# A change to a kernel

A Trainium2 kernel in raw Bass. Each change is traced through the code before it is run; then its result is given, and at the end why.

## The inputs

From the reference program:

~~~python
kernel_name = 'mk_seq_postln_d1_jaxref_r8_1ed4a5'
~~~

The reference program's inputs, by name, type and shape:

~~~text
L0_attn_u: float32 [32, 256, 128]
L0_attn_a_params: float32 [64]
L0_attn_B_w: float32 [128, 128]
L0_attn_C_w: float32 [128, 128]
L0_attn_D: float32 [128]
L0_ffn_router_w: float32 [128, 8]
L0_ffn_router_b: float32 [8]
L0_ffn_sw1: float32 [128, 256]
L0_ffn_sb1: float32 [256]
L0_ffn_sw2: float32 [256, 128]
L0_ffn_sb2: float32 [128]
L0_ffn_rw1: float32 [8, 128, 256]
L0_ffn_rb1: float32 [8, 256]
L0_ffn_rw2: float32 [8, 256, 128]
L0_ffn_rb2: float32 [8, 128]
~~~

## The kernel

This version passes the check below. Parts that the changes do not touch are left out, as marked.

~~~python
from contextlib import ExitStack
import numpy as np
import concourse.bass as bass
from concourse import mybir
F32 = mybir.dt.float32
BF16 = mybir.dt.bfloat16
I32 = mybir.dt.int32
U32 = mybir.dt.uint32
ALU = mybir.AluOpType
ACT = mybir.ActivationFunctionType
AX = mybir.AxisListType.X
P = 128
SEQ = 256
NSEQ = 32
T = NSEQ * SEQ
GT = 512
NG = T // GT
TPG = GT // P
SPG = GT // SEQ
NT = T // P
E = 8
HB = 2
HID = HB * P
PT = 2 * TPG
NP = NG // 2
PAIRS = [(a, b) for a in range(E) for b in range(a + 1, E)]
NB = len(PAIRS)
BLK = 128
NBLK = (T + NB * (BLK - 1)) // BLK
CAP = T + BLK
NULL = NB * CAP
ROW = 260
X_AT, S_AT, P_AT, I_AT = 0, P, 2 * P, 2 * P + 2
WROW = HID + HB
M9 = E + 1
EPS = 1e-5
TAB = 10 + 8 * 5
LAG = 6
DW, DZ, BATCH = 8, 16, 4
SMALL, BIG = 9, 2 + 2 * E + 2 * PT
def shape_constants():
    n = np.arange(P)
    p = np.arange(P)
    k = np.where(p <= 64, p, p - 64)
    im = p > 64
    edge = (p == 0) | (p == 64)
    ang = 2 * np.pi * np.outer(n, k) / P
    cos, sin = np.cos(ang), np.sin(ang)
    sin[:, edge] = 0
    to_basis = np.where(im, -sin, cos)
    to_turned = np.where(im, -cos, -sin)
    to_turned[:, edge] = 0
    m = np.where(edge, 1.0, 2.0)
    from_basis = np.where(im, -sin, cos) * m / P
    from_turned = np.where(im, -cos, -sin) * m / P
    from_turned[:, edge] = 0
    omega = np.zeros((P, P))
    omega[:63] = -2 * np.sin(2 * np.pi * np.outer(np.arange(1, 64), k) / P)
    omega[:, edge] = 0
    key = 2.0 ** (E - 1 - np.arange(E))
    codes = np.array([key[a] + key[b] for a, b in PAIRS])
    words = np.array([a * E + b for a, b in PAIRS])
    start = np.arange(NB) * CAP
    step = np.zeros((P, 3))
    step[:NB, 0] = start
    step[:NB, 1] = np.append(np.diff(words), 0)
    upto = np.zeros((P, NB))
    upto[:NB] = np.triu(np.ones((NB, NB)))
    blocks = np.tile(np.arange(NBLK), (P, 1))
    null = np.full((P, 1), NULL * 64 + words[-1])
    parts = {"ident": np.eye(P), "omega": omega, "to_basis": to_basis, "to_turned": to_turned,
             "from_basis": from_basis, "from_turned": from_turned,
             "before": np.triu(np.ones((P, P)), 1),
             "key": np.tile(key, (P, 1)), "codes": np.tile(codes, (P, 1)), "start": np.tile(start, (P, 1)),
             "step": step, "upto": upto, "blocks": blocks, "first": blocks * 64 * BLK + words[0], "null": null}
    where, at = {}, 0
    for name, part in parts.items():
        where[name] = (at, at + part.shape[1])
        at += part.shape[1]
    consts = np.concatenate(list(parts.values()), axis=1).astype(np.float32)
    pads = np.zeros((BLK, ROW), np.float32)
    pads[:, I_AT] = np.full(BLK, T, np.int32).view(np.float32)
    return consts, pads, where
def build(nc, consts, pads, u, a_params, B_w, C_w, D, router_w, router_b, sw1, sb1, sw2, sb2, rw1, rb1, rw2, rb2, out):
    where = shape_constants()[2]
    NCONST = where["null"][1]
    x_d = u.rearrange("b s d -> (b s) d").rearrange("(g t p) d -> g p t d", p=P, t=TPG)
    out_d = out.rearrange("b s d -> (b s) d")
    rows_d = nc.dram_tensor("slot_rows", (NULL + BLK + 1, ROW), F32).ap()
    pairs_d = nc.dram_tensor("pair_weights", (E * E, P, 2, WROW), F32).ap()
    with ExitStack() as ctx:
        def sb(name, shape, dt=F32):
            return ctx.enter_context(nc.sbuf_tensor(name, shape, dt))
        def sem(name):
            return ctx.enter_context(nc.semaphore(name))
        def sems(name, n):
            return [sem(f"{name}{i}") for i in range(n)]
        bank = [ctx.enter_context(nc.psum_tensor(f"bank{i}", [P, 512], F32)) for i in range(8)]
        ps_xT, ps_x1T, ps_b1, ps_b2, ps_r, ps_misc, ps_sh, ps_sy = bank
        ps_lg = ps_misc[:, 0:PT * E]
        ps_rank = ps_misc[:, PT * E:PT * E + (PT + 1) * NB]
        ps_w9T = ps_misc[0:PT * M9, PT * E + (PT + 1) * NB:PT * E + (PT + 1) * NB + P]
        ps_t, ps_h, ps_y = bank[0:2], (bank[2:4], bank[4:6]), bank[6:8]
        cst = sb("cst", [P, NCONST])
        def const(name):
            return cst[:, where[name][0]:where[name][1]]
        ident = const("ident")
# ... lines 108 to 123 left out
        before = sb("before", [P, P], BF16)
# ... lines 125 to 138 left out
        pay = sb("pay", [P, NT, ROW])
# ... lines 140 to 160 left out
        chosen = [sb(f"chosen{i}", [P, PT + 1, NB], BF16) for i in range(2)]
        rank = sb("rank", [P, PT, NB])
        hrank = sb("hrank", [P, PT, NB])
        carry = sb("carry", [P, 2, NB])
        slots = sb("slots", [P, PT])
        sidx = sb("sidx", [P, NT], U32)
        bt = sb("bt", [NB, 6])
        bti = sb("bti", [NB, 2], I32)
        bcmp = sb("bcmp", [NB, NBLK])
        bword = sb("bword", [1, NBLK])
        btab = sb("btab", [1, NBLK], I32)
        pad_at = sb("pad_at", [1, NB], I32)
        wb = [sb(f"wb{i}", [P, 2, WROW]) for i in range(DW)]
        xt = [sb(f"xt{i}", [P, P]) for i in range(2)]
        hid = [sb(f"hid{i}", [P, 2, HB, P]) for i in range(2)]
# ... lines 176 to 180 left out
        small_in, w_in, null_in = sem("small_in"), sem("w_in"), sem("null_in")
        set_pe, set_act, set_dve, set_pool, tab = (sem(n) for n in ("set_pe", "set_act", "set_dve", "set_pool", "tab"))
        x_in = sems("x_in", 4)
        xT_ps, uT_sb, b_ps, z_sb, run_sb, rot_sb, r_ps = (
            sem(n) for n in ("xT_ps", "uT_sb", "b_ps", "z_sb", "run_sb", "rot_sb", "r_ps"))
        stats, aggr, mv_sb, pow_sb, rstd_sb, x1_sb, x1T_ps, x1T_sb = (
            sem(n) for n in ("stats", "aggr", "mv_sb", "pow_sb", "rstd_sb", "x1_sb", "x1T_ps", "x1T_sb"))
        lg_ps, lg_sb, lgs_sb, ex_sb, route, bins_sb, w9_sb, w9T_ps, w9T_sb, meta_sb = (
            sem(n) for n in ("lg_ps", "lg_sb", "lgs_sb", "ex_sb", "route", "bins_sb", "w9_sb", "w9T_ps", "w9T_sb", "meta_sb"))
        rank_ps, rank_sb, hrank_sb, slots_sb, slot_sb = (
            sem(n) for n in ("rank_ps", "rank_sb", "hrank_sb", "slots_sb", "slot_sb"))
        sh_ps, sh_sb, sy_ps, xs_sb, scattered = (sem(n) for n in ("sh_ps", "sh_sb", "sy_ps", "xs_sb", "scattered"))
        pad_sb, table, tab_pe, tab_sb, tab_step, pads_in = (
            sem(n) for n in ("pad_sb", "table", "tab_pe", "tab_sb", "tab_step", "pads_in"))
        xs_in, wb_in, pair_in = sems("xs_in", DW), sems("wb_in", DW), sem("pair_in")
        xsT_ps, xt_sb, h_ps, h_sb, y_ps, z1_sb, y_sb, st_sb, ag_sb, mvb_sb, rstdb_sb, yo_sb = (
            sem(n) for n in ("xsT_ps", "xt_sb", "h_ps", "h_sb", "y_ps", "z1_sb", "y_sb", "st_sb", "ag_sb", "mvb_sb",
                             "rstdb_sb", "yo_sb"))
        y_out = sems("y_out", DZ)
        block = ctx.enter_context(nc.Block())
        def group(i, lag):
            return i - lag if 0 <= i - lag < NG else None
        def reused(eng, s, count):
            if count > 0:
                eng.wait_ge(s, count)
        STEPS = range(-1, NG + LAG + 1)
        def row(n):
            return pay[:, n % NT, :]
        def word(eng, n):
            return eng.value_load(btab[0:1, n:n + 1], min_val=0, max_val=NULL * 64 + 63)
        @block.sync
        def _(sp):
            small = [(cst[:, :], consts), (bw[:, :], B_w), (cw[:, :], C_w),
                     (apar[:, :], a_params.rearrange("(p o) -> p o", o=1)),
                     (dcol[:, :], D.rearrange("(p o) -> p o", o=1)),
                     (rw[:, :], router_w), (rbias[:, :], router_b.partition_broadcast(P)),
# ... lines 217 to 219 left out
            def load(g):
                reused(sp, xT_ps, g - 3)
                sp.dma_start(xg[g % 4][:, :, :], x_d[g]).then_inc(x_in[g % 4], 16)
            for dst, src in small:
                sp.dma_start(dst, src).then_inc(small_in, 16)
            for g in range(4):
                load(g)
# ... lines 227 to 231 left out
            for dst, src in big:
                sp.dma_start(dst, src).then_inc(w_in, 16)
            sp.wait_ge(set_pool, 1)
            for t in range(PT):
                sp.dma_start(rb9[t * M9:t * M9 + E, t, :], rb2).then_inc(w_in, 16)
                sp.dma_start(rb9[t * M9 + E:(t + 1) * M9, t, :], sb2.rearrange("(o d) -> o d", o=1)).then_inc(w_in, 16)
            sp.dma_start(rows_d[NULL:NULL + BLK, :], pads).then_inc(null_in, 16)
            sp.wait_ge(w_in, BIG * 16)
            sp.wait_ge(set_act, 4)
            for g in range(4, NG):
                load(g)
                a = g - 4
                if a < E - 1:
                    mine = pairs_d[a * E + a + 1:(a + 1) * E].rearrange("n p k c -> p n k c")
                    sp.dma_start(mine[:, :, 0, :], wall[:, a:a + 1, :].to_broadcast([P, E - 1 - a, WROW])).then_inc(pair_in, 16)
                    sp.dma_start(mine[:, :, 1, :], wall[:, a + 1:E, :]).then_inc(pair_in, 16)
            sp.wait_ge(pad_sb, 1)
            for e in range(NB // 2):
                at = sp.value_load(pad_at[0:1, e:e + 1], min_val=e * CAP, max_val=(e + 1) * CAP - BLK)
                sp.dma_start(rows_d[bass.ds(at, BLK), :], pads).then_inc(pads_in, 16)
            def fetch_weights(n, at):
                reused(sp, h_sb, 2 * (n - DW + 1))
                sp.dma_start(wb[n % DW][:, :, :], pairs_d[bass.ds(at & (E * E - 1), 1)]
                             .rearrange("o p k c -> (o p) k c")).then_inc(wb_in[n % DW], 16)
            def fetch_rows(n, at):
                if n >= NT:
                    sp.wait_ge(y_out[(n - NT) % DZ], ((n - NT) // DZ + 1) * 16)
                sp.dma_start(row(n), rows_d[bass.ds(at >> 6, BLK), :]).then_inc(xs_in[n % DW], 16)
            sp.wait_ge(table, 1)
            sp.wait_ge(pair_in, 2 * (E - 1) * 16)
            for n in range(DW):
                fetch_weights(n, word(sp, n))
            sp.wait_ge(scattered, NT * 16)
            sp.wait_ge(pads_in, NB * 16)
            sp.wait_ge(null_in, 16)
            for n in range(DW):
                fetch_rows(n, word(sp, n))
            for n in range(DW, NBLK):
                at = word(sp, n)
                fetch_weights(n, at)
                fetch_rows(n, at)
            for q in range(DZ):
                sp.wait_ge(y_out[q], len(range(q, NBLK, DZ)) * 16)
        @block.tensor
        def _(pe):
            mm = pe.matmul
            pe.wait_ge(small_in, SMALL * 16)
            mm(ps_b1[:, 0:1], const("omega")[0:63, :], apar[0:63, :], start=True, stop=True).then_inc(set_pe, 1)
            mm(ps_b2[:, 0:P], bw[:, :], const("to_basis"), start=True, stop=True)
            mm(ps_b2[:, P:2 * P], bw[:, :], const("to_turned"), start=True, stop=True)
            pe.transpose(ps_b2[:, 2 * P:3 * P], cw[:, :], ident).then_inc(set_pe, 1)
            pe.wait_ge(set_act, 1)
            mm(ps_x1T[:, 0:P], const("from_basis"), cwT[:, :], start=True, stop=True)
            mm(ps_x1T[:, P:2 * P], const("from_turned"), cwT[:, :], start=True, stop=True).then_inc(set_pe, 1)
            pe.transpose(ps_misc[:, 0:(E + 1) * HB], b1r[:, :], ident[0:(E + 1) * HB, 0:(E + 1) * HB]).then_inc(set_pe, 1)
            def inputs(g):
                pe.wait_ge(x_in[g % 4], g // 4 * 16 + 16)
                reused(pe, uT_sb, g)
                for t in range(TPG):
                    last = pe.transpose(ps_xT[:, t * P:(t + 1) * P], xg[g % 4][:, t, :], ident)
                last.then_inc(xT_ps, 1)
            def to_state(g):
                pe.wait_ge(uT_sb, g + 1)
                if g == 0:
                    pe.wait_ge(set_act, 2)
                    pe.wait_ge(tab, 2)
                reused(pe, z_sb, g)
                mm(ps_b1[:, :], g1T[:, :], uT[g % 2][:, :], start=True, stop=True)
                mm(ps_b2[:, :], g2T[:, :], uT[g % 2][:, :], start=True, stop=True).then_inc(b_ps, 1)
            def from_state(g):
                pe.wait_ge(rot_sb, g + 1)
                if g == 0:
                    pe.wait_ge(set_act, 3)
                    pe.wait_ge(set_dve, 1)
                reused(pe, x1_sb, g)
                for t in range(TPG):
                    c = slice(t * P, (t + 1) * P)
                    mm(ps_r[:, c], hc[g % 2][:, c], m1T[:, :], start=True, stop=False)
                    mm(ps_r[:, c], hs[g % 2][:, c], m2T[:, :], start=False, stop=False)
                    last = mm(ps_r[:, c], uT[g % 2][:, c], skip[:, :], start=False, stop=True)
                last.then_inc(r_ps, 1)
            def turned_rows(g):
                pe.wait_ge(x1_sb, g + 1)
                if g == 0:
                    pe.wait_ge(set_act, 3)
                reused(pe, x1T_sb, g)
                for t in range(TPG):
                    last = pe.transpose(ps_x1T[:, t * P:(t + 1) * P], pay[:, g * TPG + t, X_AT:X_AT + P], ident)
                last.then_inc(x1T_ps, 1)
            def logits(g):
                pe.wait_ge(x1T_sb, g + 1)
                if g == 0:
                    pe.wait_ge(set_act, 4)
                if g % 2 == 0:
                    reused(pe, lg_sb, g // 2)
                else:
                    reused(pe, w9T_sb, g // 2)
                for t in range(TPG):
                    at = (g % 2 * TPG + t) * E
                    last = mm(ps_lg[:, at:at + E], x1T[:, (g * TPG + t) * P:(g * TPG + t + 1) * P], rw[:, :],
                              start=True, stop=True)
                last.then_inc(lg_ps, 1)
            def ranks(j):
                pe.wait_ge(bins_sb, j + 1)
                c = chosen[j % 2]
                mm(ps_rank, before[:, :], c[:, :, :].rearrange("p t e -> p (t e)"), start=True, stop=False)
                for t in range(PT):
                    last = mm(ps_rank[:, (t + 1) * NB:(PT + 1) * NB].rearrange("p (t e) -> p t e", e=NB), allones[:, :],
                              c[:, t, :].unsqueeze(1).to_broadcast([P, PT - t, NB]), start=False, stop=t == PT - 1)
                last.then_inc(rank_ps, 1)
            def turned_weights(j):
                pe.wait_ge(w9_sb, j + 1)
                pe.wait_ge(rank_sb, j + 1)
                pe.transpose(ps_w9T, w9[:, :, :].rearrange("p t e -> p (t e)"), ident).then_inc(w9T_ps, 1)
            def shared_first(v):
                if v == 0:
                    pe.wait_ge(w_in, BIG * 16)
                reused(pe, sh_sb, v)
                for b in range(HB):
                    last = mm(ps_sh[:, b * 2 * P:(b + 1) * 2 * P], s1[:, b * P:(b + 1) * P], x1T[:, v * 2 * P:(v + 1) * 2 * P],
                              start=True, stop=True)
                last.then_inc(sh_ps, 1)
            def shared_second(v):
                g, j = v // 2, v // 4
                pe.wait_ge(sh_sb, v + 1)
                pe.wait_ge(w9T_sb, j + 1)
                if v % 2 == 0:
                    reused(pe, xs_sb, g)
                for t in range(2):
                    o = ps_sy[:, (v % 2 * 2 + t) * P:(v % 2 * 2 + t + 1) * P]
                    for b in range(HB):
                        mm(o, hsb[v % 2][:, b, t * P:(t + 1) * P], s2[:, b, :], start=b == 0, stop=False)
                    last = mm(o, w9T[j % 2][:, :], rb9[:, v % 4 * 2 + t, :], start=False, stop=True)
                last.then_inc(sy_ps, 1)
            for i in STEPS:
                s = group(i, LAG)
                if group(i, 0) is not None:
                    to_state(i)
                if s is not None:
                    shared_first(2 * s)
                if group(i, 1) is not None:
                    from_state(i - 1)
                if group(i, -1) is not None:
                    inputs(i + 1)
                if s is not None:
                    if s % 2 == 0:
                        turned_weights(s // 2)
                    if s == NG - 1:
                        pe.transpose(ps_xT[0:NB, 0:P], carry[:, NP % 2, :], ident).then_inc(tab_pe, 1)
                    shared_first(2 * s + 1)
                    if s == NG - 1:
                        pe.wait_ge(tab_sb, 1)
                        mm(ps_xT[0:NB, P:P + 1], const("upto")[0:NB, :], bt[:, 1:2], start=True, stop=True).then_inc(tab_pe, 1)
                    shared_second(2 * s)
                    if s == NG - 1:
                        pe.wait_ge(tab_sb, 2)
                        mm(ps_xT[0:1, 2 * P:2 * P + NBLK], bt[:, 3:4], bcmp[:, :], start=True, stop=True).then_inc(tab_pe, 1)
                if group(i, 3) is not None:
                    logits(i - 3)
                if i % 2 and group(i, 5) is not None:
                    ranks((i - 5) // 2)
                if s is not None:
                    shared_second(2 * s + 1)
                if group(i, 2) is not None:
                    turned_rows(i - 2)
            pe.wait_ge(z_sb, NG)
            pe.wait_ge(x1_sb, NG)
            pe.wait_ge(x1T_sb, NG)
            pe.wait_ge(sh_sb, 2 * NG)
            pe.wait_ge(xs_sb, NG)
            pe.wait_ge(table, 1)
            def turn(n):
                pe.wait_ge(xs_in[n % DW], n // DW * 16 + 16)
                reused(pe, xt_sb, n - 1)
                pe.transpose(ps_t[n % 2][:, 0:P], row(n)[:, X_AT:X_AT + P], ident).then_inc(xsT_ps, 1)
            def first_layer(n):
                v = n % 2
                pe.wait_ge(wb_in[n % DW], (n // DW + 1) * 16)
                pe.wait_ge(xt_sb, n + 1)
                reused(pe, h_sb, 2 * (n - 1))
                for k in range(2):
                    for b in range(HB):
                        last = mm(ps_h[v][k][:, b * P:(b + 1) * P], wb[n % DW][:, k, b * P:(b + 1) * P], xt[v][:, :], start=True, stop=True)
                    last.then_inc(h_ps, 1)
            def second_layer(n, experts):
                v = n % 2
                reused(pe, y_sb, n - 1)
                for k in range(2):
                    pe.wait_ge(h_sb, 2 * n + k + 1)
                    for b in range(HB):
                        w = w2all[:, bass.ds(experts[k], 1), b, :].rearrange("p o d -> p (o d)")
                        last = mm(ps_y[v][:, k * P:(k + 1) * P], hid[v][:, k, b, :], w, start=b == 0, stop=b == HB - 1)
                last.then_inc(y_ps, 1)
# ... lines 425 to 436 left out
        def _(pool):
            pool.memset(rb9[:, :, :], 0.0).then_inc(set_pool, 1)
            pool.memset(half[:, :], -0.5)
            pool.iota(pay[:, :, I_AT:I_AT + 1].bitcast(I32), pattern=[[P, NT], [1, 1]], base=0,
                      channel_multiplier=1).then_inc(set_pool, 1)
            pool.memset(pay[:, :, I_AT + 1:ROW], 0.0).then_inc(set_pool, 1)
            def inverse_root(g):
                v = g % 2
                pool.wait_ge(mv_sb, g + 1)
                reused(pool, x1_sb, g - 1)
                if g == 0:
                    pool.wait_ge(set_pool, 3)
                pool.tensor_tensor(rstd[v][:, :], ve[v][:, :], half[:, :], ALU.pow).then_inc(pow_sb, 1)
                pool.wait_ge(pow_sb, g + 1)
                pool.tensor_tensor(nbias[v][:, :], nm[v][:, :], rstd[v][:, :], ALU.mult).then_inc(rstd_sb, 1)
            def scatter(g):
                pool.wait_ge(slot_sb, g // 2 + 1)
                pool.wait_ge(meta_sb, g // 2 + 1)
                pool.wait_ge(xs_sb, g + 1)
                for t in range(g * TPG, (g + 1) * TPG):
                    pool.indirect_dma_start(rows_d, bass.IndirectOffsetOnAxis(ap=sidx[:, t:t + 1], axis=0),
                                            pay[:, t, :], None).then_inc(scattered, 16)
            for i in STEPS:
                if group(i, LAG + 1) is not None:
                    scatter(i - LAG - 1)
                if group(i, 1) is not None:
                    inverse_root(i - 1)
            def inverse_roots(m):
                pool.wait_ge(mvb_sb, m + 1)
                reused(pool, yo_sb, BATCH * (m - 3))
                k = min(BATCH, NBLK - BATCH * m)
                pool.tensor_tensor(rstdb[m % 4][:, 0:k], veb[m % 2][:, 0:k], half[:, 0:k], ALU.pow).then_inc(rstdb_sb, 1)
            def put(n):
                pool.wait_ge(yo_sb, n + 1)
                pool.indirect_dma_start(out_d, bass.IndirectOffsetOnAxis(ap=row(n)[:, I_AT:I_AT + 1].bitcast(U32), axis=0),
                                        z[n % DZ], None, bounds_check=T - 1, oob_is_err=False).then_inc(y_out[n % DZ], 16)
            inverse_roots(0)
            for n in range(NBLK):
                put(n)
                if n % BATCH == BATCH - 2 and n + 2 < NBLK:
                    inverse_roots(n // BATCH + 1)
        @block.scalar
        def _(act):
# ... lines 480 to 489 left out
            def input_columns(g):
                act.wait_ge(xT_ps, g + 1)
                reused(act, r_ps, g - 1)
                act.copy(uT[g % 2][:, :], ps_xT[:, :]).then_inc(uT_sb, 1)
            def row_columns(g):
                act.wait_ge(x1T_ps, g + 1)
                act.copy(x1T[:, g * GT:(g + 1) * GT], ps_x1T[:, :]).then_inc(x1T_sb, 1)
            def normalise(g):
                act.wait_ge(rstd_sb, g + 1)
                for t in range(TPG):
                    last = act.activation(pay[:, g * TPG + t, X_AT:X_AT + P], ps_r[:, t * P:(t + 1) * P], ACT.Identity,
                                          bias=nbias[g % 2][:, t:t + 1], scale=rstd[g % 2][:, t:t + 1])
                last.then_inc(x1_sb, 1)
            def shared_hidden(v):
                act.wait_ge(sh_ps, v + 1)
                reused(act, sy_ps, v - 1)
                for b in range(HB):
                    last = act.activation(hsb[v % 2][:, b, :], ps_sh[:, b * 2 * P:(b + 1) * 2 * P], ACT.Gelu, bias=sb1c[:, b:b + 1])
                last.then_inc(sh_sb, 1)
            def weight_columns(j):
                act.wait_ge(w9T_ps, j + 1)
                reused(act, sy_ps, 4 * (j - 1))
                act.copy(w9T[j % 2][:, :], ps_w9T).then_inc(w9T_sb, 1)
            def exponents(j):
                act.wait_ge(lgs_sb, j + 1)
                reused(act, meta_sb, j)
                act.activation(ex[:, :, :], lgx[:, :, :], ACT.Exp).then_inc(ex_sb, 1)
            def pad(first, last):
                act.wait_ge(pad_sb, 1)
                for e in range(first, last):
                    at = act.value_load(pad_at[0:1, e:e + 1], min_val=e * CAP, max_val=(e + 1) * CAP - BLK)
                    act.dma_start(rows_d[bass.ds(at, BLK), :], pads).then_inc(pads_in, 16)
            for i in STEPS:
                s = group(i, LAG)
                if s is not None:
                    shared_hidden(2 * s)
                if i % 2 and group(i, 5) is not None:
                    exponents((i - 5) // 2)
                if group(i, -1) is not None:
                    input_columns(i + 1)
                if s is not None:
                    if s % 2 == 0:
                        weight_columns(s // 2)
                    shared_hidden(2 * s + 1)
                    if s >= NG - 2:
                        pad(NB // 2 + 4 * (s - NG + 2), NB // 2 + 4 * (s - NG + 3))
                if group(i, 1) is not None:
                    normalise(i - 1)
                if group(i, 2) is not None:
                    row_columns(i - 2)
            pad(NB // 2 + 8, NB)
            def columns(n):
                act.wait_ge(xsT_ps, n + 1)
                reused(act, h_ps, 2 * (n - 1))
                act.copy(xt[n % 2][:, :], ps_t[n % 2][:, 0:P]).then_inc(xt_sb, 1)
            def hidden(n):
                v = n % 2
                reused(act, y_ps, n - 1)
                for k in range(2):
                    act.wait_ge(h_ps, 2 * n + k + 1)
                    for b in range(HB):
                        last = act.activation(hid[v][:, k, b, :], ps_h[v][k][:, b * P:(b + 1) * P], ACT.Gelu,
                                              bias=wb[n % DW][:, k, HID + b:HID + b + 1])
                    last.then_inc(h_sb, 1)
            columns(0)
            for n in range(NBLK):
                if n + 1 < NBLK:
                    columns(n + 1)
                hidden(n)
        @block.vector
        def _(dve):
            TT = dve.tensor_tensor
            def linker(s, inc=1):
                n = [0]
                def link(ins):
                    n[0] += inc
                    ins.then_inc(s, inc)
                    dve.wait_ge(s, n[0])
                return link, n
            link, links = linker(tab)
            dve.wait_ge(small_in, SMALL * 16)
            link(dve.tensor_scalar(lam[:, 7:8], dcol[:, :], 1.0, None, ALU.add))
            dve.tensor_scalar(skip[:, :], ident, lam[:, 7:8], None, ALU.mult)
            dve.tensor_copy(before[:, :], const("before"))
# ... lines 574 to 577 left out
            dve.memset(w9[:, :, E], 1.0)
            dve.tensor_copy(carry[:, 0, :], const("start")).then_inc(set_dve, 1)
            dve.wait_ge(set_pe, 1)
            link(dve.tensor_copy(lam[:, 2:3], ps_b1[:, 0:1]))
# ... lines 582 to 610 left out
            def seqs(a):
                return a.rearrange("p (s t) -> p s t", s=SPG)
            def in_turns(*chains):
                chains = list(chains)
                while chains:
                    for c in list(chains):
                        if next(c, chains) is chains:
                            chains.remove(c)
            def rotated(g):
                dve.wait_ge(b_ps, g + 1)
                TT(seqs(z1), seqs(ps_b1[:, :]), cos2, ALU.mult)
                yield
                TT(seqs(z2), seqs(ps_b2[:, :]), sin2, ALU.mult).then_inc(z_sb, 1)
                yield
                dve.wait_ge(z_sb, g + 1)
                for q in range(SPG):
                    c = slice(q * SEQ, (q + 1) * SEQ)
                    last = dve.tensor_tensor_scan(run[:, c], z1[:, c], z2[:, c], 0.0, op0=ALU.add, op1=ALU.add)
                last.then_inc(run_sb, 1)
                yield
                dve.wait_ge(run_sb, g + 1)
                reused(dve, r_ps, g - 1)
                TT(seqs(hc[g % 2][:, :]), seqs(run), cos2, ALU.mult)
                yield
                TT(seqs(hs[g % 2][:, :]), seqs(run), sin2, ALU.mult).then_inc(rot_sb, 1)
                yield
            def moments(g):
                v = g % 2
                dve.wait_ge(r_ps, g + 1)
                for t in range(TPG):
                    last = dve.bn_stats(st[v][:, t, :], ps_r[:, t * P:(t + 1) * P])
                last.then_inc(stats, 1)
                yield
                dve.wait_ge(stats, g + 1)
                for t in range(TPG):
                    last = dve.bn_aggr(mv[v][:, t, :], st[v][:, t, :])
                last.then_inc(aggr, 1)
                yield
                dve.wait_ge(aggr, g + 1)
                reused(dve, rstd_sb, g - 1)
                dve.tensor_scalar(ve[v][:, :], mv[v][:, :, 1], EPS, None, ALU.add)
                dve.tensor_scalar(nm[v][:, :], mv[v][:, :, 0], -1.0, None, ALU.mult).then_inc(mv_sb, 1)
                yield
            routed = [0]
            def chained(ins):
                routed[0] += 1
                ins.then_inc(route, 1)
                return routed[0]
            keys = const("key").unsqueeze(1).to_broadcast(per_e)
            codes = const("codes").unsqueeze(1).to_broadcast(per_bin)
            def over_e(a):
                return a.unsqueeze(2).to_broadcast(per_e)
            def choose(j):
                lgs = lgx[:, :, 0:E]
                dve.wait_ge(lg_ps, 2 * j + 2)
                TT(lg[:, :, :], ps_lg.rearrange("p (t e) -> p t e", e=E), rbias[:, :].unsqueeze(1).to_broadcast(per_e),
                   ALU.add).then_inc(lg_sb, 1)
                yield
                dve.wait_ge(lg_sb, j + 1)
# ... lines 670 to 710 left out
            def weigh(j):
                dve.wait_ge(ex_sb, j + 1)
                k = chained(dve.reduce_sum(rc[:, 4, :], ex[:, :, 0:E], AX))
                yield
                dve.wait_ge(route, k)
                k = chained(dve.reciprocal(rc[:, 5, :], rc[:, 4, :]))
                yield
                dve.wait_ge(route, k)
                k = chained(TT(w12[:, :, :], ex[:, :, E:E + 2], rc[:, 5, :].unsqueeze(2).to_broadcast([P, PT, 2]), ALU.mult))
                yield
                dve.wait_ge(route, k)
                reused(dve, w9T_ps, j)
                TT(wt[:, 0, :, :], hot[:, 0, :, :], over_e(w12[:, :, 1]), ALU.mult)
                k = chained(TT(wt[:, 1, :, :], hot[:, 1, :, :], over_e(w12[:, :, 0]), ALU.mult))
                yield
                tiles = slice(j * PT, (j + 1) * PT)
                dve.tensor_copy(pay[:, tiles, P_AT], w12[:, :, 1])
                k2 = chained(dve.tensor_copy(pay[:, tiles, P_AT + 1], w12[:, :, 0]))
                yield
                dve.wait_ge(route, k)
                TT(w9[:, :, 0:E], wt[:, 0, :, :], wt[:, 1, :, :], ALU.add).then_inc(w9_sb, 1)
                yield
                dve.wait_ge(route, k2)
                dve.copy_predicated(pay[:, tiles, P_AT], swap[:, :], w12[:, :, 0])
                dve.copy_predicated(pay[:, tiles, P_AT + 1], swap[:, :], w12[:, :, 1]).then_inc(meta_sb, 1)
                yield
            def slotted(j):
                dve.wait_ge(rank_ps, j + 1)
                ps = ps_rank.rearrange("p (t e) -> p t e", e=NB)
                TT(rank[:, :, :], ps[:, 0:PT, :], carry[:, j % 2, :].unsqueeze(1).to_broadcast(per_bin), ALU.add)
                yield
                TT(carry[:, 1 - j % 2, :], ps[:, PT, :], carry[:, j % 2, :], ALU.add).then_inc(rank_sb, 1)
                yield
                dve.wait_ge(rank_sb, j + 1)
                if j == NP - 1:
                    dve.tensor_copy(pad_at[:, :], carry[0:1, NP % 2, :]).then_inc(pad_sb, 1)
                TT(hrank[:, :, :], chosen[j % 2][:, 0:PT, :], rank[:, :, :], ALU.mult).then_inc(hrank_sb, 1)
                yield
                dve.wait_ge(hrank_sb, j + 1)
                dve.reduce_sum(slots[:, :], hrank[:, :, :], AX).then_inc(slots_sb, 1)
                yield
                dve.wait_ge(slots_sb, j + 1)
                dve.tensor_copy(sidx[:, j * PT:(j + 1) * PT], slots[:, :]).then_inc(slot_sb, 1)
                yield
            def summed(g):
                dve.wait_ge(sy_ps, 2 * g + 2)
                tiles = slice(g * TPG, (g + 1) * TPG)
                TT(pay[:, tiles, S_AT:S_AT + P], ps_sy[:, :].rearrange("p (t d) -> p t d", d=P), pay[:, tiles, X_AT:X_AT + P],
                   ALU.add).then_inc(xs_sb, 1)
                yield
            def block_table():
                tlink, _ = linker(tab_step)
                cnt, nb, upto, v1 = (bt[:, k:k + 1] for k in range(4))
                stp = const("step")[0:NB, :]
                dve.wait_ge(tab_pe, 1)
                tlink(TT(cnt, ps_xT[0:NB, 0:1], stp[:, 0:1], ALU.subtract))
                tlink(dve.tensor_scalar(bti[:, 0:1], cnt, float(BLK - 1), None, ALU.add))
                tlink(dve.tensor_scalar(bti[:, 1:2], bti[:, 0:1], 7, None, ALU.logical_shift_right))
                dve.tensor_copy(nb, bti[:, 1:2]).then_inc(tab_sb, 1)
                dve.wait_ge(tab_sb, 1)
                tlink(dve.tensor_scalar(bt[:, 4:5], nb, -64.0 * BLK, 64.0 * CAP, ALU.mult, ALU.add))
                tlink(TT(v1, bt[:, 4:5], stp[:, 1:2], ALU.add))
                dve.wait_ge(tab_pe, 2)
                tlink(dve.tensor_copy(upto, ps_xT[0:NB, P:P + 1]))
                dve.tensor_scalar(bcmp[:, :], const("blocks")[0:NB, :], upto, None, ALU.is_ge).then_inc(tab_sb, 1)
                dve.wait_ge(tab_pe, 3)
                tlink(TT(bword[:, :], ps_xT[0:1, 2 * P:2 * P + NBLK], const("first")[0:1, :], ALU.add))
                dve.tensor_scalar(btab[:, :], bword[:, :], const("null")[0:1, :], None, ALU.min).then_inc(table, 1)
            pair = [iter(())]
            def some(chain, n):
                for _ in range(n):
                    if next(chain, chain) is chain:
                        return
                    yield
            for i in STEPS:
                if i % 2 == 0 and group(i, 4) is not None:
                    first = []
                    if group(i, 0) is not None:
                        first.append(rotated(i))
# ... lines 790 to 793 left out
                    if group(i, LAG) is not None:
                        later.append(slotted((i - LAG) // 2))
                    in_turns(*later)
                    pair[0] = choose((i - 4) // 2)
                    in_turns(some(pair[0], 4))
                elif i % 2 and group(i, 5) is not None:
                    chains = [pair[0]]
                    if group(i, 0) is not None:
                        chains.append(rotated(i))
                    in_turns(*chains)
                    later = [weigh((i - 5) // 2)]
                    if group(i, 1) is not None:
                        later.append(moments(i - 1))
                    in_turns(*later)
                else:
                    if group(i, 0) is not None:
                        in_turns(rotated(i))
                    later = []
                    if group(i, 1) is not None:
                        later.append(moments(i - 1))
                    if i % 2 == 0 and group(i, LAG) is not None:
                        later.append(slotted((i - LAG) // 2))
                    in_turns(*later)
                if group(i, LAG) is not None:
                    if i - LAG == NG - 1:
                        block_table()
                    in_turns(summed(i - LAG))
            def mix(n):
                v, x, o = n % 2, row(n), z[n % DZ]
                if n >= DZ:
                    dve.wait_ge(y_out[n % DZ], n // DZ * 16)
                dve.wait_ge(y_ps, n + 1)
                dve.scalar_tensor_tensor(out=o, in0=ps_y[v][:, 0:P], scalar=x[:, P_AT:P_AT + 1], in1=x[:, S_AT:S_AT + P],
                                         op0=ALU.mult, op1=ALU.add).then_inc(z1_sb, 1)
                yield
                dve.wait_ge(z1_sb, n + 1)
                dve.scalar_tensor_tensor(out=o, in0=ps_y[v][:, P:2 * P], scalar=x[:, P_AT + 1:P_AT + 2], in1=o,
                                         op0=ALU.mult, op1=ALU.add).then_inc(y_sb, 1)
                yield
            def stats_of(n):
# ... lines 834 to 841 left out
                if k == BATCH - 1 or n == NBLK - 1:
                    dve.wait_ge(ag_sb, n + 1)
                    reused(dve, rstdb_sb, m - 1)
                    dve.tensor_scalar(veb[m % 2][:, 0:k + 1], mvb[m % 4][:, 0:k + 1, 1], EPS, None, ALU.add).then_inc(mvb_sb, 1)
                    yield
            def normalise_out(n):
                m, k = n // BATCH, n % BATCH
                dve.wait_ge(rstdb_sb, m + 1)
                dve.tensor_scalar(z[n % DZ], z[n % DZ], mvb[m % 4][:, k, 0:1], rstdb[m % 4][:, k:k + 1],
                                  ALU.subtract, ALU.mult).then_inc(yo_sb, 1)
                yield
            for n in range(1, NBLK + 2):
# ... lines 854 to 863 left out
_INS = ['L0_attn_u', 'L0_attn_a_params', 'L0_attn_B_w', 'L0_attn_C_w', 'L0_attn_D', 'L0_ffn_router_w', 'L0_ffn_router_b',
        'L0_ffn_sw1', 'L0_ffn_sb1', 'L0_ffn_sw2', 'L0_ffn_sb2', 'L0_ffn_rw1', 'L0_ffn_rb1', 'L0_ffn_rw2', 'L0_ffn_rb2']
_OUTS = [((NSEQ, SEQ, P), 'float32')]
def kernel(**inputs):
# ... lines 868 to 873 left out
    consts, pads, _ = shape_constants()
    for name, a in [("consts", consts), ("pads", pads)] + [(n, inputs[n]) for n in _INS]:
        a = _np.ascontiguousarray(a)
        arrays[f"in_{name}_dram"] = a
        args.append(nc.dram_tensor(f"in_{name}_dram", a.shape, _mybir.dt.from_np(a.dtype), kind="ExternalInput").ap())
    for i, (shape, dtype) in enumerate(_OUTS):
        dt = _mybir.dt.from_np(_np.dtype(dtype))
        args.append(nc.dram_tensor(f"out_{i}_dram", shape, dt, kind="ExternalOutput").ap())
# ... lines 882 to 886 left out
~~~

## The check

Each version is built for the chip and then run in the instruction-level simulator with its race detector on. The run must end, and the outputs must be finite and agree with the reference within bounds. A version can fail by a data race, a semaphore race, a deadlock, NaN or inf, wrong values, a read of memory that it has not written, or a refusal by the build. The simulator fills memory that was never written with NaN and refuses most reads of bytes that still belong to an earlier tile. The race detector takes semaphore waits and drains, with what follows from them, as order. Queue order serves between TensorE's matmuls and transposes, except in the row-tile case below; on another engine it does not order a compute instruction's write after an earlier compute instruction's read, whatever the distance. It also counts as data races, when nothing orders them, two engines on one PSUM bank and 32-partition quadrant, reads included; two matmuls from different row tiles of one tiling mode into one bank and quadrant; and two Pool instructions in which different Q7 cores both read or both write the same 16 partitions, the cores being counted from each operand's start partition. A wait on an engine's compute instruction covers its earlier compute instructions. Most reads of SBUF or PSUM bytes last written under another tensor's name are refused, padding included.

## Change 1, to the kernel above

~~~diff
--- before.py
+++ after.py
@@ -29,6 +29,7 @@
 NBLK = (T + NB * (BLK - 1)) // BLK
 CAP = T + BLK
 NULL = NB * CAP
+EARLY = ((NP - 1) * PT * P - NB * (BLK - 1) + BLK - 1) // BLK
 ROW = 260
 X_AT, S_AT, P_AT, I_AT = 0, P, 2 * P, 2 * P + 2
 WROW = HID + HB
@@ -61,18 +62,19 @@
     codes = np.array([key[a] + key[b] for a, b in PAIRS])
     words = np.array([a * E + b for a, b in PAIRS])
     start = np.arange(NB) * CAP
+    null = NULL // BLK * E * E + words[-1]
+    over = null + E * E * NBLK
     step = np.zeros((P, 3))
     step[:NB, 0] = start
-    step[:NB, 1] = np.append(np.diff(words), 0)
+    step[:NB, 1] = over - start // BLK * E * E - words
     upto = np.zeros((P, NB))
     upto[:NB] = np.triu(np.ones((NB, NB)))
     blocks = np.tile(np.arange(NBLK), (P, 1))
-    null = np.full((P, 1), NULL * 64 + words[-1])
     parts = {"ident": np.eye(P), "omega": omega, "to_basis": to_basis, "to_turned": to_turned,
              "from_basis": from_basis, "from_turned": from_turned,
              "before": np.triu(np.ones((P, P)), 1),
              "key": np.tile(key, (P, 1)), "codes": np.tile(codes, (P, 1)), "start": np.tile(start, (P, 1)),
-             "step": step, "upto": upto, "blocks": blocks, "first": blocks * 64 * BLK + words[0], "null": null}
+             "step": step, "upto": upto, "blocks": blocks, "first": over + blocks * E * E, "null": np.full((P, 1), null)}
     where, at = {}, 0
     for name, part in parts.items():
         where[name] = (at, at + part.shape[1])
@@ -86,7 +88,8 @@
     NCONST = where["null"][1]
     x_d = u.rearrange("b s d -> (b s) d").rearrange("(g t p) d -> g p t d", p=P, t=TPG)
     out_d = out.rearrange("b s d -> (b s) d")
-    rows_d = nc.dram_tensor("slot_rows", (NULL + BLK + 1, ROW), F32).ap()
+    rows_d = nc.dram_tensor("slot_rows", (NULL + 2 * BLK, ROW), F32).ap()
+    blocks_d = rows_d.rearrange("(n p) c -> n p c", p=BLK)
     pairs_d = nc.dram_tensor("pair_weights", (E * E, P, 2, WROW), F32).ap()
     with ExitStack() as ctx:
         def sb(name, shape, dt=F32):
@@ -164,9 +167,9 @@
         carry = sb("carry", [P, 2, NB])
         slots = sb("slots", [P, PT])
         sidx = sb("sidx", [P, NT], U32)
-        bt = sb("bt", [NB, 6])
+        bt = sb("bt", [NB, 10])
         bti = sb("bti", [NB, 2], I32)
-        bcmp = sb("bcmp", [NB, NBLK])
+        bcmp = sb("bcmp", [NB, 2, NBLK])
         bword = sb("bword", [1, NBLK])
         btab = sb("btab", [1, NBLK], I32)
         pad_at = sb("pad_at", [1, NB], I32)
@@ -189,7 +192,8 @@
             sem(n) for n in ("lg_ps", "lg_sb", "lgs_sb", "ex_sb", "route", "bins_sb", "w9_sb", "w9T_ps", "w9T_sb", "meta_sb"))
         rank_ps, rank_sb, hrank_sb, slots_sb, slot_sb = (
             sem(n) for n in ("rank_ps", "rank_sb", "hrank_sb", "slots_sb", "slot_sb"))
-        sh_ps, sh_sb, sy_ps, xs_sb, scattered = (sem(n) for n in ("sh_ps", "sh_sb", "sy_ps", "xs_sb", "scattered"))
+        sh_ps, sh_sb, sy_ps, xs_sb, scattered, scattered_last = (
+            sem(n) for n in ("sh_ps", "sh_sb", "sy_ps", "xs_sb", "scattered", "scattered_last"))
         pad_sb, table, tab_pe, tab_sb, tab_step, pads_in = (
             sem(n) for n in ("pad_sb", "table", "tab_pe", "tab_sb", "tab_step", "pads_in"))
         xs_in, wb_in, pair_in = sems("xs_in", DW), sems("wb_in", DW), sem("pair_in")
@@ -207,7 +211,7 @@
         def row(n):
             return pay[:, n % NT, :]
         def word(eng, n):
-            return eng.value_load(btab[0:1, n:n + 1], min_val=0, max_val=NULL * 64 + 63)
+            return eng.value_load(btab[0:1, n:n + 1], min_val=0, max_val=NULL // BLK * E * E + E * E - 1)
         @block.sync
         def _(sp):
             small = [(cst[:, :], consts), (bw[:, :], B_w), (cw[:, :], C_w),
@@ -245,10 +249,6 @@
                     mine = pairs_d[a * E + a + 1:(a + 1) * E].rearrange("n p k c -> p n k c")
                     sp.dma_start(mine[:, :, 0, :], wall[:, a:a + 1, :].to_broadcast([P, E - 1 - a, WROW])).then_inc(pair_in, 16)
                     sp.dma_start(mine[:, :, 1, :], wall[:, a + 1:E, :]).then_inc(pair_in, 16)
-            sp.wait_ge(pad_sb, 1)
-            for e in range(NB // 2):
-                at = sp.value_load(pad_at[0:1, e:e + 1], min_val=e * CAP, max_val=(e + 1) * CAP - BLK)
-                sp.dma_start(rows_d[bass.ds(at, BLK), :], pads).then_inc(pads_in, 16)
             def fetch_weights(n, at):
                 reused(sp, h_sb, 2 * (n - DW + 1))
                 sp.dma_start(wb[n % DW][:, :, :], pairs_d[bass.ds(at & (E * E - 1), 1)]
@@ -256,20 +256,28 @@
             def fetch_rows(n, at):
                 if n >= NT:
                     sp.wait_ge(y_out[(n - NT) % DZ], ((n - NT) // DZ + 1) * 16)
-                sp.dma_start(row(n), rows_d[bass.ds(at >> 6, BLK), :]).then_inc(xs_in[n % DW], 16)
+                sp.dma_start(row(n), blocks_d[bass.ds(at >> 6, 1)].rearrange("o p c -> (o p) c")).then_inc(xs_in[n % DW], 16)
+            def pad(e):
+                sp.wait_ge(pad_sb, 1)
+                at = sp.value_load(pad_at[0:1, e:e + 1], min_val=e * CAP, max_val=(e + 1) * CAP - BLK)
+                sp.dma_start(rows_d[bass.ds(at, BLK), :], pads).then_inc(pads_in, 16)
             sp.wait_ge(table, 1)
             sp.wait_ge(pair_in, 2 * (E - 1) * 16)
             for n in range(DW):
                 fetch_weights(n, word(sp, n))
-            sp.wait_ge(scattered, NT * 16)
-            sp.wait_ge(pads_in, NB * 16)
-            sp.wait_ge(null_in, 16)
-            for n in range(DW):
-                fetch_rows(n, word(sp, n))
-            for n in range(DW, NBLK):
+            sp.wait_ge(scattered, (NT - PT) * 16)
+            for n in range(NBLK):
+                if n == EARLY:
+                    sp.wait_ge(table, 2)
+                    sp.wait_ge(scattered_last, PT * 16)
+                    sp.wait_ge(pads_in, NB * 16)
+                    sp.wait_ge(null_in, 16)
                 at = word(sp, n)
-                fetch_weights(n, at)
+                if n >= DW:
+                    fetch_weights(n, at)
                 fetch_rows(n, at)
+                if n < EARLY and n % 2:
+                    pad(n // 2)
             for q in range(DZ):
                 sp.wait_ge(y_out[q], len(range(q, NBLK, DZ)) * 16)
         @block.tensor
@@ -363,8 +371,19 @@
                         mm(o, hsb[v % 2][:, b, t * P:(t + 1) * P], s2[:, b, :], start=b == 0, stop=False)
                     last = mm(o, w9T[j % 2][:, :], rb9[:, v % 4 * 2 + t, :], start=False, stop=True)
                 last.then_inc(sy_ps, 1)
+            def counts(k):
+                pe.wait_ge(rank_sb, NP - 1 + k)
+                pe.transpose(ps_xT[0:NB, 0:P], carry[:, (NP - 1 + k) % 2, :], ident).then_inc(tab_pe, 1)
+            def sums(k):
+                pe.wait_ge(tab_sb, 2 * k + 1)
+                mm(ps_xT[0:NB, P:P + 1], const("upto")[0:NB, :], bt[:, 1:2], start=True, stop=True).then_inc(tab_pe, 1)
+            def words(k):
+                pe.wait_ge(tab_sb, 2 * k + 2)
+                n = EARLY if k == 0 else NBLK - EARLY
+                mm(ps_xT[0:1, 2 * P:2 * P + n], bt[:, 5:6], bcmp[:, 1, 0:n], start=True, stop=True).then_inc(tab_pe, 1)
             for i in STEPS:
                 s = group(i, LAG)
+                table_of = {NG - 4: 0, NG - 2: 1}.get(s)
                 if group(i, 0) is not None:
                     to_state(i)
                 if s is not None:
@@ -376,16 +395,14 @@
                 if s is not None:
                     if s % 2 == 0:
                         turned_weights(s // 2)
-                    if s == NG - 1:
-                        pe.transpose(ps_xT[0:NB, 0:P], carry[:, NP % 2, :], ident).then_inc(tab_pe, 1)
+                    if table_of is not None:
+                        counts(table_of)
                     shared_first(2 * s + 1)
-                    if s == NG - 1:
-                        pe.wait_ge(tab_sb, 1)
-                        mm(ps_xT[0:NB, P:P + 1], const("upto")[0:NB, :], bt[:, 1:2], start=True, stop=True).then_inc(tab_pe, 1)
+                    if table_of is not None:
+                        sums(table_of)
                     shared_second(2 * s)
-                    if s == NG - 1:
-                        pe.wait_ge(tab_sb, 2)
-                        mm(ps_xT[0:1, 2 * P:2 * P + NBLK], bt[:, 3:4], bcmp[:, :], start=True, stop=True).then_inc(tab_pe, 1)
+                    if table_of is not None:
+                        words(table_of)
                 if group(i, 3) is not None:
                     logits(i - 3)
                 if i % 2 and group(i, 5) is not None:
@@ -399,7 +416,7 @@
             pe.wait_ge(x1T_sb, NG)
             pe.wait_ge(sh_sb, 2 * NG)
             pe.wait_ge(xs_sb, NG)
-            pe.wait_ge(table, 1)
+            pe.wait_ge(table, 2)
             def turn(n):
                 pe.wait_ge(xs_in[n % DW], n // DW * 16 + 16)
                 reused(pe, xt_sb, n - 1)
@@ -455,7 +472,7 @@
                 pool.wait_ge(xs_sb, g + 1)
                 for t in range(g * TPG, (g + 1) * TPG):
                     pool.indirect_dma_start(rows_d, bass.IndirectOffsetOnAxis(ap=sidx[:, t:t + 1], axis=0),
-                                            pay[:, t, :], None).then_inc(scattered, 16)
+                                            pay[:, t, :], None).then_inc(scattered if g < NG - 2 else scattered_last, 16)
             for i in STEPS:
                 if group(i, LAG + 1) is not None:
                     scatter(i - LAG - 1)
@@ -514,11 +531,10 @@
                 act.wait_ge(lgs_sb, j + 1)
                 reused(act, meta_sb, j)
                 act.activation(ex[:, :, :], lgx[:, :, :], ACT.Exp).then_inc(ex_sb, 1)
-            def pad(first, last):
+            def pad(e):
                 act.wait_ge(pad_sb, 1)
-                for e in range(first, last):
-                    at = act.value_load(pad_at[0:1, e:e + 1], min_val=e * CAP, max_val=(e + 1) * CAP - BLK)
-                    act.dma_start(rows_d[bass.ds(at, BLK), :], pads).then_inc(pads_in, 16)
+                at = act.value_load(pad_at[0:1, e:e + 1], min_val=e * CAP, max_val=(e + 1) * CAP - BLK)
+                act.dma_start(rows_d[bass.ds(at, BLK), :], pads).then_inc(pads_in, 16)
             for i in STEPS:
                 s = group(i, LAG)
                 if s is not None:
@@ -532,12 +548,12 @@
                         weight_columns(s // 2)
                     shared_hidden(2 * s + 1)
                     if s >= NG - 2:
-                        pad(NB // 2 + 4 * (s - NG + 2), NB // 2 + 4 * (s - NG + 3))
+                        for e in range(4):
+                            pad(EARLY // 2 + 4 * (s - NG + 2) + e)
                 if group(i, 1) is not None:
                     normalise(i - 1)
                 if group(i, 2) is not None:
                     row_columns(i - 2)
-            pad(NB // 2 + 8, NB)
             def columns(n):
                 act.wait_ge(xsT_ps, n + 1)
                 reused(act, h_ps, 2 * (n - 1))
@@ -556,6 +572,8 @@
                 if n + 1 < NBLK:
                     columns(n + 1)
                 hidden(n)
+                if n % 3 == 0 and EARLY // 2 + 8 + n // 3 < NB:
+                    pad(EARLY // 2 + 8 + n // 3)
         @block.vector
         def _(dve):
             TT = dve.tensor_tensor
@@ -758,24 +776,38 @@
                 TT(pay[:, tiles, S_AT:S_AT + P], ps_sy[:, :].rearrange("p (t d) -> p t d", d=P), pay[:, tiles, X_AT:X_AT + P],
                    ALU.add).then_inc(xs_sb, 1)
                 yield
-            def block_table():
-                tlink, _ = linker(tab_step)
-                cnt, nb, upto, v1 = (bt[:, k:k + 1] for k in range(4))
+            tlink, _ = linker(tab_step)
+            def block_table(k):
+                cnt, nb, upto, before_, taken, nval = (bt[:, c:c + 1] for c in range(6))
+                nall, room = bt[:, 6:7], bt[:, 7:8]
                 stp = const("step")[0:NB, :]
-                dve.wait_ge(tab_pe, 1)
+                n = slice(0, EARLY) if k == 0 else slice(0, NBLK - EARLY)
+                dve.wait_ge(tab_pe, 3 * k + 1)
                 tlink(TT(cnt, ps_xT[0:NB, 0:1], stp[:, 0:1], ALU.subtract))
-                tlink(dve.tensor_scalar(bti[:, 0:1], cnt, float(BLK - 1), None, ALU.add))
+                tlink(dve.tensor_scalar(bti[:, 0:1], cnt, float(k * (BLK - 1)), None, ALU.add))
                 tlink(dve.tensor_scalar(bti[:, 1:2], bti[:, 0:1], 7, None, ALU.logical_shift_right))
-                dve.tensor_copy(nb, bti[:, 1:2]).then_inc(tab_sb, 1)
-                dve.wait_ge(tab_sb, 1)
-                tlink(dve.tensor_scalar(bt[:, 4:5], nb, -64.0 * BLK, 64.0 * CAP, ALU.mult, ALU.add))
-                tlink(TT(v1, bt[:, 4:5], stp[:, 1:2], ALU.add))
-                dve.wait_ge(tab_pe, 2)
+                if k == 0:
+                    dve.memset(taken, 0.0)
+                    dve.tensor_copy(nb, bti[:, 1:2]).then_inc(tab_sb, 1)
+                else:
+                    tlink(dve.tensor_copy(nall, bti[:, 1:2]))
+                    TT(nb, nall, taken, ALU.subtract).then_inc(tab_sb, 1)
+                dve.wait_ge(tab_sb, 2 * k + 1)
+                dve.wait_ge(tab_pe, 3 * k + 2)
                 tlink(dve.tensor_copy(upto, ps_xT[0:NB, P:P + 1]))
-                dve.tensor_scalar(bcmp[:, :], const("blocks")[0:NB, :], upto, None, ALU.is_ge).then_inc(tab_sb, 1)
-                dve.wait_ge(tab_pe, 3)
-                tlink(TT(bword[:, :], ps_xT[0:1, 2 * P:2 * P + NBLK], const("first")[0:1, :], ALU.add))
-                dve.tensor_scalar(btab[:, :], bword[:, :], const("null")[0:1, :], None, ALU.min).then_inc(table, 1)
+                tlink(TT(before_, upto, nb, ALU.subtract))
+                tlink(dve.tensor_scalar(bcmp[:, 0, n], const("blocks")[0:NB, n], before_, None, ALU.is_ge))
+                tlink(TT(room, before_, taken, ALU.subtract))
+                tlink(dve.tensor_scalar(nval, room, float(E * E), stp[:, 1:2], ALU.mult, ALU.add))
+                dve.scalar_tensor_tensor(out=bcmp[:, 1, n], in0=const("blocks")[0:NB, n], scalar=upto, in1=bcmp[:, 0, n],
+                                         op0=ALU.is_ge, op1=ALU.subtract).then_inc(tab_sb, 1)
+                if k == 0:
+                    tlink(dve.tensor_scalar(room, before_, -1.0, float(EARLY), ALU.mult, ALU.add))
+                    tlink(dve.tensor_scalar(taken, room, 0.0, nb, ALU.max, ALU.min))
+                dve.wait_ge(tab_pe, 3 * k + 3)
+                at = slice(0, EARLY) if k == 0 else slice(EARLY, NBLK)
+                tlink(TT(bword[:, at], ps_xT[0:1, 2 * P:2 * P + n.stop], const("first")[0:1, n], ALU.add))
+                dve.tensor_scalar(btab[:, at], bword[:, at], const("null")[0:1, :], None, ALU.min).then_inc(table, 1)
             pair = [iter(())]
             def some(chain, n):
                 for _ in range(n):
@@ -815,8 +847,8 @@
                         later.append(slotted((i - LAG) // 2))
                     in_turns(*later)
                 if group(i, LAG) is not None:
-                    if i - LAG == NG - 1:
-                        block_table()
+                    if i - LAG in (NG - 4, NG - 2):
+                        block_table(int(i - LAG == NG - 2))
                     in_turns(summed(i - LAG))
             def mix(n):
                 v, x, o = n % 2, row(n), z[n % DZ]
~~~

### Trace

**Step 1. The hunks in order.**
- `EARLY` is new. Constants: T=8192, NG=16, NT=64, PT=8, NP=8, NB=28, NBLK=91, CAP=8320, NULL=232960, LAG=6.
- `shape_constants`: `step[:,1]`, `first` and `null` are redefined in units of one block times 64.
- `rows_d` grows to NULL+256 rows; `blocks_d` is a view of it by blocks.
- `bt` goes to 10 columns and `bcmp` to `[NB, 2, NBLK]`.
- New semaphore `scattered_last`; `word` gets a new `max_val`.
- sync: the early pad loop is removed, `fetch_rows` reads `blocks_d`, and pads are interleaved with fetches. The waits become `scattered` 56*16, then at n==EARLY `table` 2, `scattered_last`, `pads_in`, `null_in`.
- tensor: `counts`, `sums`, `words` run at s=12 and s=14 on bank `ps_xT`; the tail waits `table` 2.
- gpsimd: scatters of g>=14 increment `scattered_last`.
- scalar: `pad(e)` takes one index and is spread over the hidden loop.
- vector: `block_table(k)` runs twice, at i=18 and i=20.

**Step 2. EARLY and the views.** (7*8*128 - 28*127 + 127)//128 = 3739//128 = 29. After seven pairs 7168 rows are counted. Full blocks number at least (7168-3556)/128 = 28.2, so at least 29. CAP/128=65 and NULL/128=1820, both whole. `rows_d` has 233216 rows, or 1822 blocks, so the rearrange divides. `max_val` is 1820*64+63 = 116543, inside the view. These counts hold.

**Step 3. Constants.** Is every table word exact in fp32? `over` = 1820*64+words[-1]+64*91, about 122,000, well below 2^24. Word for block b of pair e: nval = 64*(before-taken) negated through `room`? `room` = before_ - taken and nval = 64*room + over - start/128*64 - word. bword = first - nval = 64*(b-before+taken) + start block*64 + word. The mask is (b>=upto)-(b>=before), which is -1 inside the pair's range and 0 elsewhere. Outside every range the word is `first` >= over > null, and the min gives null. The arithmetic agrees.

**Step 4. Which carry does `counts(0)` read?** `slotted(6)` writes `carry[:, 1 - j % 2, :]` = index 1 and brings `rank_sb` to 7. `counts(0)` waits `rank_sb` 7 and reads (7+0)%2 = 1. `counts(1)` waits 8 and reads index 0, written by `slotted(7)`. Nothing rewrites index 1 after j=6, so the transposes read settled data.

**Step 5. Is `ps_xT` free at i=18?** The last `inputs` is g=15 at i=14. `to_state(15)` at i=15 waits `uT_sb` 16, so the scalar copy out of the bank has ended before PE reaches i=18. `counts(1)` waits `rank_sb` 8, incremented after the vector queue passed the `tlink` wait on its last read of the bank. No bank conflict arises there.

**Step 6. Can the handshake at i=18 proceed?** Question: does either engine wait, before its half, on something the other issues later?

PE at i=18: s=12, `table_of` = 0. Its order is `shared_first(24)`, `turned_weights(6)`, `counts(0)`, `shared_first(25)`, then `sums(0)`:
`pe.wait_ge(tab_sb, 2 * k + 1)`, that is `tab_sb` >= 1. Only after that come `shared_second(24)`, `words(0)` and then `logits(i - 3)` = `logits(15)`.

Vector at i=18: i is even and `group(18, 4)` = 14 is in range, so the first branch is taken. It runs `slotted((18-6)//2)` = `slotted(6)` in `later`. Then `pair[0] = choose((i - 4) // 2)` = `choose(7)` and `in_turns(some(pair[0], 4))`. Only after the branch does `block_table(0)` follow.

`some` calls `next(chain, chain)` at once, which emits the head of `choose(7)`: `dve.wait_ge(lg_ps, 2 * j + 2)` = `lg_ps` >= 16, and the read of `ps_lg`.

**Step 7. Who brings `lg_ps` to 16?** Its only visible increment is `last.then_inc(lg_ps, 1)` in `logits`, once per g. `logits(0)` is at i=3, `logits(7)` at i=10, `logits(14)` at i=17, `logits(15)` at i=18. When PE stands at `sums(0)` the value is 15.

And who brings `tab_sb` to 1? Only `block_table(0)`: `dve.tensor_copy(nb, bti[:, 1:2]).then_inc(tab_sb, 1)`, behind the `lg_ps` 16 wait in the vector queue. PE waits for vector's `tab_sb`, and vector waits for PE's `lg_ps`. Each increment lies behind the other engine's blocked wait in an in-order queue. This is a cycle on every schedule.

**Step 8. Could left-out lines break it?** `choose` is partly left out after its second wait, but its head, with the `lg_ps` wait, is printed. The four left-out lines before `slotted` in the branch come before this point and cannot move `block_table(0)` ahead of `choose(7)`. For comparison, the earlier placement ran at i=21: `group(21, 4)` and `group(21, 5)` are None, so no `choose` preceded the table, and `logits(15)` was already issued at i=18. The move by three steps created the crossing. At i=20 no `choose` is started either, so `block_table(1)` alone would be clear.

**Step 9. Remaining places.** Pads: sync issues n=1,3,...,27, giving e=0..13. Scalar gives 14..21 at s=14 and 15, then 22..27 at n=0,3,...,15. That totals 28, matching `pads_in` NB*16, and n=15 is below EARLY. `scattered` gets 14*4=56 DMAs and `scattered_last` 8, matching both waits. Early fetches read only full blocks, whose rows the late scatters and the pads do not address. The new vector operands are SBUF or one PSUM input, starting at partition 0, which is legal.

**Step 10. Weighing.** One fault was found and it is certain: the PE and vector queues block each other at i=18. It comes before any output, row fetch or late pad, so nothing in the tail can fail sooner. The forecast is that the run stops with PE at `tab_sb` >= 1 and vector at `lg_ps` >= 16.

Verdict before the run: it deadlocks (chance of passing: 3 in 100).

### Result

The version deadlocked.

~~~text
DeadlockException: Deadlock detected!
simulate(): machine quiescent with 18 timeline(s) still parked — deadlock:
  Core 0: DVE waits for PE, PE waits for DVE.
  Core 0: DVE is stuck at I-11950 (TensorTensor, kernel.py:684): lg_ps (Sem127) is 15 and must be >= 16. PE I-3622 (M
~~~

## Trying a fix

Steps 6 and 7 found it: the parked DVE TensorTensor is the head of `choose(7)`, with `lg_ps` at 15 of 16; the PE entry is cut. `block_table(0)` must run before `choose(7)`, since moving `logits(15)` would touch its `w9T_sb` bank wait.

~~~diff
--- before.py
+++ after.py
@@ -827,4 +827,6 @@
                         later.append(slotted((i - LAG) // 2))
                     in_turns(*later)
+                    if i - LAG == NG - 4:
+                        block_table(0)
                     pair[0] = choose((i - 4) // 2)
                     in_turns(some(pair[0], 4))
@@ -848,6 +850,6 @@
                     in_turns(*later)
                 if group(i, LAG) is not None:
-                    if i - LAG in (NG - 4, NG - 2):
-                        block_table(int(i - LAG == NG - 2))
+                    if i - LAG == NG - 2:
+                        block_table(1)
                     in_turns(summed(i - LAG))
             def mix(n):
~~~

After `slotted(6)` brings `rank_sb` to 7, `block_table(0)` answers PE through `tab_sb` 1 and 2; `shared_second(24)` needs only `xs_sb` 12 and `w9T_sb` 7, both free of the table. PE then issues `logits(15)`, and `choose(7)` follows. No count or size changes. The remaining risk is a fault the deadlock hid, in the table arithmetic or in early row fetches beside late scatters and pads; both recount well, so a pass is likely. Chance of passing: 83 in 100.

The patched version passed the check.

The run confirms that the patch cures the fault; the patched version was not run on a chip. The two edits passed together, neither alone. `choose(7)` now starts behind `block_table(0)` and its PE round trips. "must run before" is too strong: by the printed lines `logits(15)` could stand between `turned_weights(6)` and `sums(0)`, its wait unchanged; that was not run, and part of `choose` is left out. "needs only" omits `pe.wait_ge(sh_sb, v + 1)`, 25 for `shared_second(24)`.

## Why change 1 failed

An engine's later instructions sit behind its own blocked wait, so a handshake can proceed only if neither queue, before it gives its answer, waits for something that the other issues behind its wait for that answer. The rule comes from the code: the waits stand in in-order queues. Before the change the table's late place protected these lines, with `logits` and `choose` all issued ahead of it. A chip would hang too, since the Trainium skill's page on debugging hangs names unsatisfiable semaphore waits as a cause.

The trace in hindsight. The cause was the right one, and steps 6 and 7 decided it. Step 8 met left-out lines in `choose` and before `slotted`, and the verdict did not rest on them. The failing run settled nothing about the word arithmetic of step 3 or the early row fetches of step 9, since it stopped earlier. The patched version leaves both as change 1 wrote them, so its pass supports them on the inputs of the check, though no run tested either alone.

To carry over. When a two-engine handshake is moved to another step of a software-pipelined loop, list for that exact step what each queue issues before its answer, and check that no wait there needs something the other queue issues behind its wait for that answer.
